# Two gated cross-attention layers, with dense and expert feed-forward blocks

A Trainium2 kernel in raw Bass, and a series of changes to it. Each change is traced through the code, then its result is given.

The kernel runs two layers over four batches of 512 tokens: each has a cross-attention part and a feed-forward part, dense with Gelu in the first layer and a shared unit plus eight routed experts in the second. The attention splits queries and keys into three bfloat16 parts, stacks them as rows of `q_op` and `k_op` together with mask, maximum and ones rows, and computes scores by matmuls that contract up to 100 of these rows. The feed-forward parts run as `Fori` loops over batches: Vector normalises into `xn`, Tensor transposes it through `T_BANK`, Scalar copies it to `xnT`, Tensor multiplies into `U_BANK` and `D_BANK`, and Vector adds the result to `x`. Five instruction streams are written by hand and ordered only by semaphores and each engine's queue. The semaphores listed in `FROM_ONE` are raised to 1 before the work starts, and the waits on them carry a leading 1.

## The inputs

The reference program's inputs, by name, type and shape:

~~~text
x: float32 [4, 512, 256]
ctx_1024: float32 [4, 512, 256]
mask_BxS2_bf1: bool [4, 512]
mask_Bx1xSxS2_if1: int32 [4, 1, 512, 512]
g_xattn: float32 [2]
g_ffn: float32 [2]
L0_xattn_Wq: float32 [256, 256]
L0_xattn_bq: float32 [256]
L0_xattn_Wk: float32 [256, 256]
L0_xattn_bk: float32 [256]
L0_xattn_Wv: float32 [256, 256]
L0_xattn_bv: float32 [256]
L0_xattn_Wp: float32 [256, 256]
L0_xattn_bp: float32 [256]
L0_ffn_w1: float32 [1024, 256]
L0_ffn_b1: float32 [1024]
L0_ffn_w2: float32 [256, 1024]
L0_ffn_b2: float32 [256]
L1_xattn_W_q: float32 [256, 256]
L1_xattn_b_q: float32 [256]
L1_xattn_W_k: float32 [256, 256]
L1_xattn_b_k: float32 [256]
L1_xattn_W_v: float32 [256, 256]
L1_xattn_b_v: float32 [256]
L1_xattn_W_o: float32 [256, 256]
L1_xattn_b_o: float32 [256]
L1_ffn_w_router: float32 [8, 256]
L1_ffn_w1_stack: float32 [8, 256, 256]
L1_ffn_w2_stack: float32 [8, 256, 256]
L1_ffn_ws1: float32 [512, 256]
L1_ffn_ws2: float32 [256, 512]
~~~

## The kernel

This version passes the check below. Parts that the changes do not touch are left out, as marked.

~~~python
from contextlib import ExitStack
import numpy as np
import concourse.bass as bass
from concourse import mybir
F32 = mybir.dt.float32
BF16 = mybir.dt.bfloat16
I32 = mybir.dt.int32
U32 = mybir.dt.uint32
U8 = mybir.dt.uint8
ALU = mybir.AluOpType
ACT = mybir.ActivationFunctionType
AX = mybir.AxisListType
P = 128
B, S, D = 4, 512, 256
HEADS, HD = 16, 16
NT = S // P
KT = D // P
HID = 1024
HT = HID // P
EXPERTS, EF, SF = 8, 256, 512
UNITS = EXPERTS + 1
EPS = 1e-5
BIG = 1e30
LOWEST = -3e38
SCALE = HD ** -0.5
VW = 32
PARTS = 6 * HD
MAX_K = PARTS + 1
ST_K = MAX_K + 3
Q_PART = [0, 1, 2, 0, 1, 0]
K_PART = [0, 0, 0, 1, 1, 2]
ITEMS = 4
READS = 2 * (3 + 6) + 1
CONSTS = 8
LN_LINKS, GATE_LINKS = 21, 20
STEPS = 16
def unit_tiles(e):
    return (SF if e == 0 else EF) // P
def unit_start(e):
    return sum(unit_tiles(j) for j in range(e))
TILES = unit_start(UNITS)
# ... lines 42 to 74 left out
def bass_flamingo(nc, d, out):
    ctx = ExitStack()
    with ctx:
        def sb(name, shape, dt=F32):
            return ctx.enter_context(nc.sbuf_tensor(name, shape, dt))
        def sem(name):
            return ctx.enter_context(nc.semaphore(name))
        x = sb("x_tok", [P, B * NT, D])
        big = sb("operands", [P, 2 * 2 * HEADS * S], BF16)
        q_op = big[:, 0:2 * HEADS * S].rearrange("p (s h n) -> p s h n", s=2, h=HEADS)
        k_op = big[:, 2 * HEADS * S:].rearrange("p (s h n) -> p s h n", s=2, h=HEADS)
        probs = sb("probs", [P, 2, 4, S])
        parts = sb("parts", [P, ITEMS, 3, S], BF16)
# ... lines 88 to 93 left out
        rest = sb("rest", [P, S])
        values = sb("values", [P, NT, HEADS, VW])
        v_tmp = sb("v_tmp", [P, 2, D])
        o_tok = sb("o_tok", [P, NT, D])
# ... lines 98 to 118 left out
        nw = sb("nw", [P, 4, NT])
        max_q = sb("max_q", [P, HEADS * NT])
        m_rest = sb("m_rest", [HEADS * NT, 2, P])
        m_parts = sb("m_parts", [HEADS * NT, 3, P], BF16)
        rec = sb("rec", [P, NT, 4])
        upd = v_tmp
# ... lines 125 to 132 left out
        ps = ctx.enter_context(nc.psum_tensor("ps", [P, 8, S], F32))
        ST_BANK, MAX_BANK, PV_BANK, A_BANK, B_BANK = (0, 1, 2), (3, 4), 5, 6, 7
# ... lines 135 to 167 left out
        A_END, B_END = [], []
        for l in range(2):
            A_END.append(max(v for e, v in a_order.items() if e[0] == l))
            B_END.append(max(v for e, v in b_order.items() if e[0] == l))
        scratch = nc.dram_tensor("qk_parts", [2 * B * ITEMS, 8, 3, HD, S], BF16, kind="Internal").ap()
        def batch(l, n):
            return l * B + n
        ff = [dict((k, sem(f"ff{l}_{k}")) for k in (
            "ln", "t_filled", "t_drained", "u_filled", "u_drained", "h_ready", "d_filled", "d_drained",
            "w_in", "w_ok", "r_filled", "g_diff", "g_exp", "gate", "x_done")) for l in range(2)]
        FROM_ONE = {"pe": ("t_filled", "d_filled"), "act": ("t_drained", "u_drained"), "dve": ("d_drained", "gate")}
        def count_from_one(eng, who):
            for l in range(2):
                for k in FROM_ONE[who]:
                    eng.sem_inc(ff[l][k], 1)
        alpha_ok = sem("alpha_ok")
        w2_sums = sem("w2_sums")
        stood = sem("stood")
        chain0, chain1 = sem("dve_chain_ff0"), sem("dve_chain_ff1")
        U_BANK, D_BANK, T_BANK, R_BANK = (0, 1, 2, 3), (4, 5), 6, 7
        fview = big[:, :].bitcast(F32)
        hid = fview[:, 0:HT * S].rearrange("p (t n) -> p t n", t=HT)
        hid_e = fview[:, 0:2 * 4 * S].rearrange("p (b t n) -> p b t n", b=2, t=4)
        w1_s = fview[:, 4096:4096 + KT * HID].rearrange("p (k n) -> p k n", k=KT)
        w2_s = fview[:, 6144:6144 + HT * D].rearrange("p (k n) -> p k n", k=HT)
        w1_n = fview[:, 8192:8192 + HT * D].rearrange("p (k n) -> p k n", k=HT)
        w1_abs = fview[:, 10240:10240 + HT * D].rearrange("p (k n) -> p k n", k=HT)
        w2_abs = fview[:, 12288:12288 + HT * D].rearrange("p (k n) -> p k n", k=HT)
        we1 = fview[:, 4096:4096 + EXPERTS * KT * EF].rearrange("p (e k n) -> p e k n", e=EXPERTS, k=KT)
        we2 = fview[:, 8192:8192 + EXPERTS * KT * D].rearrange("p (e k n) -> p e k n", e=EXPERTS, k=KT)
        ws1 = fview[:, 12288:12288 + KT * SF].rearrange("p (k n) -> p k n", k=KT)
        ws2 = fview[:, 13312:13312 + 4 * D].rearrange("p (k n) -> p k n", k=4)
        alpha1 = sb("alpha1", [P, HT])
        b1_col = sb("b1_col", [P, HT])
        alpha2 = fview[:, 14336:14336 + D]
        b2_bc = fview[:, 14336 + D:14336 + 2 * D]
# ... lines 204 to 209 left out
        hot = sb("hot", [P, 2, EXPERTS])
        gate = sb("gate", [P, NT, UNITS])
        iota_e = sb("iota_e", [P, EXPERTS])
        ones_f = sb("ones_f", [P, P])
        block = ctx.enter_context(nc.Block())
        @block.sync
        def _(sp):
            def load(dst, src, s):
                sp.dma_start(dst, src).then_inc(s, 16)
# ... lines 219 to 227 left out
            def load_ctx(dst, n, s):
                load(dst[:, :, :], d["ctxT"][n].rearrange("(k p) n -> p k n", p=P), s)
            def ctx_k_load(l, n):
                if batch(l, n):
                    pl, pn = divmod(batch(l, n) - 1, B)
                    sp.wait_ge(a_filled, a_order[(pl, "J", pn, 3)])
                load_ctx(ctx_k, n, ctxk_in)
            def ctx_v_load(l, n):
                if batch(l, n):
                    pl, pn = divmod(batch(l, n) - 1, B)
                    sp.wait_ge(b_filled, b_order[(pl, "V", pn, 1)])
                load_ctx(ctx_v, n, ctxv_in)
            def mask_loads(n):
                for j in range(4):
                    if n or j:
                        sp.wait_ge(m_stage_free, 4 * n + j)
                    src = d["mask_q"] if j < 2 else d["mask_k"]
                    h = j % 2
                    load(m_stage[:, :, :], src[n].rearrange("(t p) k -> p t k", p=P)[:, 2 * h:2 * h + 2, :],
                         mstage_in)
            def spill_parts(l, n):
                g = batch(l, n)
                for it in range(ITEMS):
                    sp.wait_ge(split_done, ITEMS * g + it + 1)
                    sp.wait_ge(mid_done, ITEMS * g + it + 1)
                    for j in range(3):
                        load(scratch[ITEMS * g + it, :, j, :, :], parts[:, it, j, :], spill[it])
            def fill_slot(l, n):
                g = batch(l, n)
                sl = g % 2
                if g >= 2:
                    sp.wait_ge(st_filled, 64 * (g - 1))
                sp.wait_ge(maskrow, g + 1)
                load(k_op[PARTS:PARTS + 1, sl, :, :], mask_row[:, :].unsqueeze(1).to_broadcast([1, HEADS, S]), slot_in[sl])
                for it in range(ITEMS):
                    sp.wait_ge(spill[it], 48 * (g + 1))
                    src, h0 = scratch[ITEMS * g + it], 8 * (it % 2)
                    if it < 2:
                        r0 = 0
                        for k in (3, 2, 1):
                            load(q_op[r0:r0 + k * HD, sl, h0:h0 + 8, :],
                                 src[:, 0:k, :, :].rearrange("h j d n -> (j d) h n"), slot_in[sl])
                            r0 += k * HD
                    else:
                        for b, j in enumerate(K_PART):
                            load(k_op[b * HD:(b + 1) * HD, sl, h0:h0 + 8, :],
                                 src[:, j, :, :].rearrange("h d n -> d h n"), slot_in[sl])
            def fill_max_rows(l, n):
                g = batch(l, n)
                sp.wait_ge(m_split, g + 1)
                for j in range(3):
                    r = MAX_K + j
                    load(q_op[r:r + 1, g % 2, :, :].rearrange("p h (t n) -> p (h t) n", n=P), m_parts[:, j, :],
                         maxrow_in[g % 2])
            def row_mask(l, n):
                g = batch(l, n)
                if g:
                    sp.wait_ge(maskrow, g)
                load(mrow8[:, :], d["mask_row"][n:n + 1, :], mrow_in)
# ... lines 287 to 296 left out
            ctx_k_load(0, 0)
            for n in range(1, B):
                load(x[:, n * NT:(n + 1) * NT, :], d["x"][n].rearrange("(t p) n -> p t n", p=P), x_in[n])
            for l in range(2):
                if l:
                    load_weights(1)
                    ctx_k_load(1, 0)
                row_mask(l, 0)
                ctx_v_load(l, 0)
                if l:
                    mask_loads(0)
                    sp.wait_ge(ff[0]["d_filled"], 1 + 2 * B)
                load(q_op[PARTS:MAX_K, :, :, :], d["ones_row"][0:1], rows_in)
                load(k_op[PARTS:ST_K, :, :, :], d["ones_row"], rows_in)
                sp.wait_ge(rows_in, 32 * (l + 1))
                spill_parts(l, 0)
                fill_slot(l, 0)
                ctx_k_load(l, 1)
                if l:
                    mask_loads(1)
                row_mask(l, 1)
                spill_parts(l, 1)
                fill_slot(l, 1)
                fill_max_rows(l, 0)
                for n in range(B):
                    if n + 1 < B:
# ... lines 323 to 333 left out
                sp.wait_ge(st_filled, 64 * B * (l + 1))
                w = ff[l]["w_in"]
                if l == 0:
                    load(w1_s, d["w1T"].rearrange("(k p) n -> p k n", p=P), w)
# ... lines 338 to 347 left out
            with sp.Fori(0, B) as n:
                sp.wait_ge(ff[1]["d_drained"], 1 + n * 2 * UNITS + 2 * UNITS)
                sp.dma_start(out[bass.ds(n, 1), :, :].rearrange("a (t p) n -> p (a t) n", p=P),
                             x[:, bass.ds(n * NT, NT), :]).then_inc(out_done, 16)
            sp.wait_ge(out_done, 16 * B)
        @block.gpsimd
        def _(pool):
# ... lines 355 to 359 left out
            def attention(l):
                for _, kind, n, k in plans[l]:
                    g = batch(l, n)
                    item = ITEMS * g + k
                    if kind == "H":
                        src = f[:, k, :] if l == 1 and k >= 2 else rotated[:, :]
                        pool.wait_ge(hi_done, item + 1)
                        if item:
                            pool.wait_ge(mid_done, item)
                            pool.wait_ge(split_done, item)
                        pool.tensor_tensor(rest[:, :], src, parts[:, k, 0, :], ALU.subtract).then_inc(rest_done, 1)
                    if kind == "D":
                        pool.wait_ge(mid_done, item + 1)
                        pool.wait_ge(rest_done, item + 1)
                        pool.tensor_tensor(parts[:, k, 2, :], rest[:, :], parts[:, k, 1, :],
                                           ALU.subtract).then_inc(split_done, 1)
            attention(0)
            attention(1)
            s = ff[1]
            with pool.Fori(0, B) as n:
                for e in range(UNITS):
                    for t in range(unit_tiles(e)):
                        o = unit_start(e) + t
                        pool.wait_ge(s["u_drained"], 1 + n * TILES + o + 1)
                        h = hid_e[:, e % 2, t, :]
                        pool.tensor_tensor(h, h, h, ALU.mult).then_inc(s["h_ready"], 1)
        @block.scalar
        def _(act):
# ... lines 388 to 390 left out
            def attention(l):
                for e in plans[l]:
                    _, kind, n, k = e
                    g = batch(l, n)
                    if kind == "T":
                        act.wait_ge(a_filled, a_order[e])
                        act.copy(xnT[:, k, :], ps[:, A_BANK, :]).then_inc(a_drained, 1)
                    if kind == "J":
                        act.wait_ge(a_filled, a_order[e])
                        if g:
                            act.wait_ge(split_done, ITEMS * (g - 1) + k + 1)
                        act.activation(f[:, k, :], ps[:, A_BANK, :], ACT.Identity,
                                       bias=bqk[:, l, k:k + 1]).then_inc(a_drained, 1)
                    if kind == "STEP":
                        G = STEPS * g + k
                        for j in range(4):
                            o = 4 * G + j
                            act.wait_ge(st_filled, o + 1)
                            if G >= 2 and j == 0:
                                act.wait_ge(pv_done, G - 1)
                            act.activation(probs[:, G % 2, j, :], ps[:, ST_BANK[o % 3], :], ACT.Exp,
                                           scale=SCALE).then_inc(exp_done, 1)
                    if kind == "E":
                        act.wait_ge(pv_done, STEPS * g + 4 * k + 4)
                        if 4 * g + k >= 2:
                            pl, pn = divmod((4 * g + k - 2) // 4, B)
                            act.wait_ge(b_filled, b_order[(pl, "OT", pn, (k - 2) % 4)])
                        act.copy(o_heads[:, k % 2, :], ps[:, PV_BANK, :]).then_inc(heads_out, 1)
                    if kind == "OF":
                        act.wait_ge(a_filled, a_order[e])
                        if g:
                            pl, pn = divmod(g - 1, B)
                            act.wait_ge(b_filled, b_order[(pl, "OP", pn, 1)])
                        act.copy(o_feat[:, k, :], ps[:, A_BANK, :]).then_inc(a_drained, 1)
            def transposed(s, n):
                for k in range(KT):
                    act.wait_ge(s["t_filled"], 1 + n * KT + k + 1)
                    act.copy(xnT[:, k, :], ps[:, T_BANK, :]).then_inc(s["t_drained"], 1)
            def gelu(n):
                s = ff[0]
                for t in range(HT):
                    act.wait_ge(s["u_filled"], n * HT + t + 1)
                    if t == 0:
                        act.wait_ge(s["d_filled"], 1 + n * 2)
                    act.activation(hid[:, t, :], ps[:, U_BANK[t % 4], :], ACT.Gelu, bias=b1_col[:, t:t + 1],
                                   scale=alpha1[:, t:t + 1]).then_inc(s["u_drained"], 1)
            attention(0)
            s = ff[0]
            act.wait_ge(s["w_in"], 16 * 5)
            act.activation(w2_abs, w2_s, ACT.Abs).then_inc(s["w_ok"], 1)
# ... lines 441 to 445 left out
            with act.Fori(0, B - 1) as n:
                gelu(n)
                transposed(s, n + 1)
            gelu(B - 1)
            attention(1)
            s = ff[1]
            transposed(s, 0)
            def rectify(n, e):
                for t in range(unit_tiles(e)):
                    o = unit_start(e) + t
                    act.wait_ge(s["u_filled"], n * TILES + o + 1)
                    if t == 0:
                        act.wait_ge(s["d_filled"], 1 + n * 2 * UNITS + max(0, 2 * (e - 1)))
                    act.activation(hid_e[:, e % 2, t, :], ps[:, U_BANK[o % 4], :],
                                   ACT.Relu).then_inc(s["u_drained"], 1)
            def second_weight(n):
                act.wait_ge(s["g_diff"], n * 1 + 1)
                act.activation(g_w[:, :, 1:2], g_w[:, :, 0:1], ACT.Exp).then_inc(s["g_exp"], 1)
            second_weight(0)
            with act.Fori(0, B - 1) as n:
                for e in range(UNITS):
                    rectify(n, e)
                transposed(s, n + 1)
                second_weight(n + 1)
            for e in range(UNITS):
                rectify(B - 1, e)
        @block.tensor
        def _(pe):
            def bank_a(e):
                if a_order[e] > 1:
                    pe.wait_ge(a_drained, a_order[e] - 1)
                return ps[:, A_BANK, :]
            def bank_b(e):
                if b_order[e] > 1:
                    pe.wait_ge(b_drained, b_order[e] - 1)
                return ps[:, B_BANK, :]
            def max_scores(g, s, qt):
                o, sl = 64 * g + 4 * s + qt, g % 2
                if s == 0 and qt == 0:
                    pe.wait_ge(slot_in[sl], 16 * READS * (g // 2 + 1))
                if o >= 2:
                    pe.wait_ge(max_drained, o - 1)
                pe.matmul(ps[:, MAX_BANK[o % 2], :], q_op[0:MAX_K, sl, s, qt * P:(qt + 1) * P],
                          k_op[0:MAX_K, sl, s, :], start=True, stop=True).then_inc(max_filled, 1)
            def scores(l, g, s, j):
                o, sl, h, kt = 64 * g + 4 * s + j, g % 2, 4 * (s // 4) + j, s % 4
# ... lines 492 to 495 left out
                if o >= 3:
                    pe.wait_ge(exp_done, o - 2)
                mm = pe.matmul(ps[:, ST_BANK[o % 3], :], k_op[0:ST_K, sl, h, kt * P:(kt + 1) * P],
                               q_op[0:ST_K, sl, h, :], start=True, stop=(l == 0))
                if l:
                    mm = pe.matmul(ps[:, ST_BANK[o % 3], :], ident_b[:, :], m_add_k[:, g % 3, kt, :],
# ... lines 502 to 514 left out
            def attention(l):
                for e in plans[l]:
# ... lines 517 to 549 left out
                    if kind == "M":
                        bank = bank_b(e)
                        pe.wait_ge(max_drained, 64 * (g + 1))
                        pe.transpose(bank[0:HEADS * NT, 0:P], max_q[:, :], ident[:, :]).then_inc(b_filled, 1)
                    if kind == "V":
                        bank = bank_b(e)
# ... lines 556 to 599 left out
                                mm = pe.matmul(bank[:, t * D:(t + 1) * D], o_feat[:, c, tok:tok + P],
                                               w_att[:, 3, c, :], start=(c == 0), stop=(c == KT - 1))
                        mm.then_inc(b_filled, 1)
            def leave_attention(l):
                pe.wait_ge(a_drained, A_END[l])
                pe.wait_ge(b_drained, B_END[l])
                pe.wait_ge(exp_done, 64 * B * (l + 1))
                pe.wait_ge(max_drained, 64 * B * (l + 1))
                pe.wait_ge(heads_out, 4 * B * (l + 1))
            def tokens(s, n):
                pe.wait_ge(s["ln"], n * 1 + 1)
                for k in range(KT):
                    pe.wait_ge(s["t_drained"], 1 + n * KT + k)
                    for t in range(NT):
                        mm = pe.transpose(ps[:, T_BANK, t * P:(t + 1) * P], xn[:, t, k * P:(k + 1) * P], ident[:, :])
                    mm.then_inc(s["t_filled"], 1)
            def up0(n):
                s = ff[0]
                pe.wait_ge(s["t_drained"], 1 + n * KT + KT)
                for t in range(HT):
                    pe.wait_ge(s["u_drained"], 1 + n * HT + max(0, t - 3))
                    for c in range(KT):
                        mm = pe.matmul(ps[:, U_BANK[t % 4], :], w1_s[:, c, t * P:(t + 1) * P], xnT[:, c, :],
                                       start=(c == 0), stop=(c == KT - 1))
                    mm.then_inc(s["u_filled"], 1)
            def down0(n):
                s = ff[0]
                pe.wait_ge(s["u_drained"], 1 + n * HT + HT)
                for half in range(2):
                    pe.wait_ge(s["d_drained"], 1 + n * 2)
                    for t in range(2):
                        tok = (2 * half + t) * P
                        for c in range(HT):
                            mm = pe.matmul(ps[:, D_BANK[half], t * D:(t + 1) * D], hid[:, c, tok:tok + P],
                                           w2_s[:, c, :], start=(c == 0), stop=(c == HT - 1))
                    mm.then_inc(s["d_filled"], 1)
            count_from_one(pe, "pe")
            pe.wait_ge(const_in, 16 * CONSTS)
            pe.wait_ge(const_ok, 4)
            attention(0)
            leave_attention(0)
            s = ff[0]
            pe.wait_ge(s["w_ok"], 1)
            for c in range(HT):
                mm = pe.matmul(ps[:, D_BANK[0], 0:D], ones_f[:, :], w2_abs[:, c, :], start=(c == 0), stop=(c == HT - 1))
            mm.then_inc(w2_sums, 1)
            tokens(s, 0)
            pe.wait_ge(s["w_ok"], 3)
            pe.wait_ge(alpha_ok, 2)
            with pe.Fori(0, B - 1) as n:
                up0(n)
                tokens(s, n + 1)
                down0(n)
            up0(B - 1)
            down0(B - 1)
            pe.wait_ge(s["u_drained"], 1 + HT * B)
            pe.wait_ge(s["d_drained"], 1 + 2 * B)
            pe.wait_ge(s["t_drained"], 1 + KT * B)
            attention(1)
            leave_attention(1)
            s = ff[1]
            def route(n):
                pe.wait_ge(s["t_drained"], 1 + n * KT + KT)
                pe.wait_ge(s["gate"], 1 + n * 1)
                for t in range(NT):
                    for c in range(KT):
                        mm = pe.matmul(ps[:, R_BANK, t * EXPERTS:(t + 1) * EXPERTS], xnT[:, c, t * P:(t + 1) * P],
                                       w_rt[:, c, :], start=(c == 0), stop=(c == KT - 1))
                mm.then_inc(s["r_filled"], 1)
            def up1(n, e):
                for t in range(unit_tiles(e)):
                    o = unit_start(e) + t
                    pe.wait_ge(s["u_drained"], 1 + n * TILES + max(0, o - 3))
                    for c in range(KT):
                        w = ws1[:, c, t * P:(t + 1) * P] if e == 0 else we1[:, e - 1, c, t * P:(t + 1) * P]
                        mm = pe.matmul(ps[:, U_BANK[o % 4], :], w, xnT[:, c, :], start=(c == 0), stop=(c == KT - 1))
                    mm.then_inc(s["u_filled"], 1)
            def down1(n, e):
                pe.wait_ge(s["h_ready"], n * TILES + unit_start(e) + unit_tiles(e))
                for half in range(2):
                    pe.wait_ge(s["d_drained"], 1 + n * 2 * UNITS + max(0, 2 * e + half - 1))
                    for t in range(2):
                        tok, last = (2 * half + t) * P, unit_tiles(e) - 1
                        for c in range(unit_tiles(e)):
                            w = ws2[:, c, :] if e == 0 else we2[:, e - 1, c, :]
                            mm = pe.matmul(ps[:, D_BANK[half], t * D:(t + 1) * D], hid_e[:, e % 2, c, tok:tok + P],
                                           w, start=(c == 0), stop=(c == last))
                    mm.then_inc(s["d_filled"], 1)
            tokens(s, 0)
            pe.wait_ge(s["w_in"], 16 * 5)
            route(0)
            def experts(n, last):
                up1(n, 0)
                for e in range(1, UNITS):
                    up1(n, e)
                    down1(n, e - 1)
                if not last:
                    tokens(s, n + 1)
                    route(n + 1)
                down1(n, UNITS - 1)
            with pe.Fori(0, B - 1) as n:
                experts(n, False)
            experts(B - 1, True)
        @block.vector
        def _(dve):
            links = [0]
            def link(ins):
                links[0] += 1
                ins.then_inc(chain, 1)
                dve.wait_ge(chain, links[0])
            def stand():
                dve.sem_inc(stood, 1)
            def layer_norm(rows, count):
                for t in range(NT):
                    last = dve.bn_stats(stats[:, t, :], rows[:, t, :])
                count(last)
                stand()
                for t in range(NT):
                    last = dve.bn_aggr(mv[:, t, :], stats[:, t, :])
                count(last)
                v, y, a = nw[:, 0, :], nw[:, 1, :], nw[:, 2, :]
                count(dve.tensor_scalar(v, mv[:, :, 1], EPS, None, ALU.add))
                count(dve.tensor_scalar(nw[:, 3, :].bitcast(I32), v.bitcast(I32), 1, None, ALU.arith_shift_right))
                count(dve.tensor_scalar(y.bitcast(I32), nw[:, 3, :].bitcast(I32), -1.0, float(0x5F3759DF),
                                        ALU.mult, ALU.add))
                for _ in range(4):
                    count(dve.tensor_tensor(a, y, y, ALU.mult))
                    count(dve.tensor_tensor(a, a, v, ALU.mult))
                    count(dve.tensor_scalar(a, a, -0.5, 1.5, ALU.mult, ALU.add))
                    count(dve.tensor_tensor(y, y, a, ALU.mult))
                for t in range(NT):
                    last = dve.tensor_scalar(xn[:, t, :], rows[:, t, :], mv[:, t, 0:1], nw[:, 1, t:t + 1],
                                             ALU.subtract, ALU.mult)
                return last
            def attention(l):
                for e in plans[l]:
                    _, kind, n, k = e
                    g = batch(l, n)
                    item = ITEMS * g + k
                    if kind == "LN":
                        if l == 0:
                            dve.wait_ge(x_in[n], 16)
                        else:
                            dve.wait_ge(ff[0]["x_done"], 2 * n + 2)
                        if n:
                            dve.wait_ge(a_filled, a_order[(l, "T", n - 1, 1)])
                        elif l:
                            dve.wait_ge(ff[0]["t_filled"], 1 + KT * B)
                        layer_norm(x[:, n * NT:(n + 1) * NT, :], link).then_inc(ln_done, 1)
                    if kind == "C":
                        mask_batch(e, n)
                    if kind == "R":
                        dve.wait_ge(b_filled, b_order[e])
                        if item:
                            dve.wait_ge(rest_done, item)
                        dve.tensor_tensor(rot_tmp, ps[:, B_BANK, :], sin_t, ALU.mult).then_inc(b_drained, 1)
                        link(dve.tensor_tensor(rotated[:, :], f[:, k, :], cos_t, ALU.mult))
                        dve.wait_ge(b_drained, b_order[e])
                        link(dve.tensor_tensor(rotated[:, :], rotated[:, :], rot_tmp, ALU.add))
                    if kind == "H":
# ... lines 760 to 778 left out
                    if kind == "M":
                        dve.wait_ge(b_filled, b_order[e])
                        if g:
                            dve.wait_ge(maxrow_in[(g - 1) % 2], 48 * ((g - 1) // 2 + 1))
                        dve.tensor_scalar(m_rest[:, 0, :], ps[0:HEADS * NT, B_BANK, 0:P], -1.0, None,
                                          ALU.mult).then_inc(b_drained, 1)
                        dve.wait_ge(b_drained, b_order[e])
# ... lines 786 to 791 left out
                    if kind == "V":
# ... lines 793 to 798 left out
                        for t in range(2):
                            tile = 2 * k + t
                            on = key_on[:, n * NT + tile:n * NT + tile + 1] if l == 0 else 1.0
                            dve.tensor_scalar(values[:, tile, :, 0:HD], v_tmp[:, t, :].rearrange("p (h c) -> p h c", h=HEADS),
                                              on, None, ALU.mult)
                            last = dve.tensor_scalar(values[:, tile, :, HD:HD + 1], ones_f[:, 0:HEADS].unsqueeze(2),
                                                     on, None, ALU.mult)
                        if k:
# ... lines 807 to 831 left out
            def key_mask_row(l, g):
                dve.wait_ge(mrow_in, 16 * (g + 1))
                if g:
                    dve.wait_ge(slot_in[(g - 1) % 2], 16 * READS * ((g - 1) // 2 + 1))
                ops = (-1.0, BIG, ALU.add, ALU.mult) if l == 0 else (0.0, None, ALU.mult)
                dve.tensor_scalar(mask_row[:, :], mrow8[:, :], *ops).then_inc(maskrow, 1)
            def mask_batch(e, n):
                for h in range(2):
                    dve.wait_ge(mstage_in, 16 * (4 * n + h + 1))
                    dve.tensor_scalar(m_on[:, 2 * h:2 * h + 2, :], m_stage[:, :, :], 0.0, None,
                                      ALU.not_equal).then_inc(m_stage_free, 1)
                dve.wait_ge(m_stage_free, 4 * n + 2)
                link(dve.tensor_reduce(row_any[:, 0, :], m_on[:, :, :], AX.X, ALU.max))
                link(dve.tensor_scalar(row_any[:, 1, :], row_any[:, 0, :], BIG, None, ALU.mult))
                for t in range(NT):
                    last = dve.tensor_scalar(m_add_q[:, n % 2, t, :], m_on[:, t, :], -1.0, row_any[:, 1, t:t + 1],
                                             ALU.add, ALU.mult)
                link(last)
                for h in range(2):
                    dve.wait_ge(mstage_in, 16 * (4 * n + 2 + h + 1))
                    last = dve.tensor_scalar(m_on[:, 2 * h:2 * h + 2, :], m_stage[:, :, :], 0.0, None,
                                             ALU.not_equal).then_inc(m_stage_free, 1)
                dve.wait_ge(m_stage_free, 4 * n + 4)
                dve.wait_ge(b_filled, b_order[e])
                dve.tensor_scalar(any_bc, ps[:, B_BANK, :], 1.0, None, ALU.min).then_inc(b_drained, 1)
                dve.wait_ge(b_drained, b_order[e])
                link(dve.tensor_scalar(any_big, any_bc, BIG, None, ALU.mult))
                for t in range(NT):
                    last = dve.scalar_tensor_tensor(m_add_k[:, (B + n) % 3, t, :], m_on[:, t, :], -1.0, any_big,
                                                    ALU.add, ALU.mult)
                last.then_inc(m_ready, 1)
            def row_max(l, g, h, qt):
# ... lines 864 to 869 left out
                if l == 0:
                    dve.tensor_reduce(to, bank, AX.X, ALU.max).then_inc(max_drained, 1)
                else:
                    dve.wait_ge(max_drained, o)
                    dve.tensor_tensor_reduce(junk, bank, m_add_q[:, (g - B) % 2, qt, :], 1.0, LOWEST,
                                             ALU.add, ALU.max, to).then_inc(max_drained, 1)
            count_from_one(dve, "dve")
            dve.wait_ge(const_in, 16 * CONSTS)
            dve.wait_ge(const_ok, 4)
            link(dve.tensor_copy(key_on[:, :], km8[:, :]))
            dve.wait_ge(gate_ok, 1)
            link(dve.tensor_scalar(tok_gate[:, :], key_on[:, :], tanhg[:, 0:1], None, ALU.mult))
            attention(0)
            def ff_norm(s, l, n, count):
                dve.wait_ge(x_upd, n * 2 + 2 + 2 * B * l)
                dve.wait_ge(s["t_filled"], 1 + n * KT)
                layer_norm(x[:, bass.ds(n * NT, NT), :], count).then_inc(s["ln"], 1)
            s = ff[0]
            dve.wait_ge(a_filled, A_END[0])
            ff_norm(s, 0, 0, link)
            dve.wait_ge(s["w_in"], 16 * 5)
            link(dve.tensor_reduce(alpha1[:, :], w1_n, AX.X, ALU.add, apply_absolute_value=True))
            dve.tensor_scalar(alpha1[:, :], alpha1[:, :], 1.0 / D, None, ALU.mult).then_inc(alpha_ok, 1)
            dve.wait_ge(w2_sums, 1)
            dve.tensor_scalar(alpha2[:, :], ps[:, D_BANK[0], 0:D], 1.0 / HID, None, ALU.mult).then_inc(alpha_ok, 1)
            dve.wait_ge(alpha_ok, 2)
            def looped(sem_, per, n, start):
                made = [start]
                def count(ins):
                    made[0] += 1
                    ins.then_inc(sem_, 1)
                    dve.wait_ge(sem_, n * per + made[0])
                return count
            def output0(n, count):
                for half in range(2):
                    dve.wait_ge(s["d_filled"], 1 + n * 2 + half + 1)
                    dve.tensor_tensor(upd[:, :, :], ps[:, D_BANK[half], :].rearrange("p (t n) -> p t n", t=2),
                                      alpha2[:, :].unsqueeze(1).to_broadcast([P, 2, D]), ALU.mult).then_inc(s["d_drained"], 1)
                    dve.wait_ge(s["d_drained"], 1 + n * 2 + half + 1)
                    count(dve.tensor_tensor(upd[:, :, :], upd[:, :, :], b2_bc[:, :].unsqueeze(1).to_broadcast([P, 2, D]),
                                            ALU.add))
                    rows = x[:, bass.ds(n * NT + 2 * half, 2), :]
                    dve.scalar_tensor_tensor(rows, upd[:, :, :], tanhg[:, 2:3], rows, ALU.mult,
                                             ALU.add).then_inc(s["x_done"], 1)
                    dve.wait_ge(s["x_done"], n * 2 + half + 1)
            PER0 = LN_LINKS + 2
            with dve.Fori(0, B - 1) as n:
                c = looped(chain0, PER0, n, 0)
                ff_norm(s, 0, n + 1, c)
                output0(n, c)
            output0(B - 1, looped(chain0, PER0, B - 1, 0))
            attention(1)
            s = ff[1]
            def gating(n, count):
                dve.wait_ge(s["r_filled"], n * 1 + 1)
                count(dve.tensor_copy(logit[:, :, :], ps[:, R_BANK, 0:NT * EXPERTS].rearrange("p (t n) -> p t n", t=NT)))
                stand()
                for t in range(NT):
                    last = dve.max(top[:, t, :], logit[:, t, :])
                count(last)
                stand()
# ... lines 931 to 934 left out
                dve.tensor_tensor(g_w[:, :, 0:1], top[:, :, 1:2], top[:, :, 0:1], ALU.subtract).then_inc(s["g_diff"], 1)
                dve.wait_ge(s["g_exp"], n * 1 + 1)
                count(dve.tensor_scalar(g_w[:, :, 2:3], g_w[:, :, 1:2], 1.0, None, ALU.add))
                count(dve.reciprocal(g_w[:, :, 2:3], g_w[:, :, 2:3]))
                count(dve.tensor_scalar(g_w[:, :, 2:3], g_w[:, :, 2:3], tanhg[:, 3:4], None, ALU.mult))
                count(dve.tensor_tensor(g_w[:, :, 3:4], g_w[:, :, 1:2], g_w[:, :, 2:3], ALU.mult))
                for t in range(NT):
                    count(dve.tensor_scalar(hot[:, 0, :], iota_e[:, :], top_f[:, t, 0:1], g_w[:, t, 2:3], ALU.is_equal, ALU.mult))
                    count(dve.tensor_scalar(hot[:, 1, :], iota_e[:, :], top_f[:, t, 1:2], g_w[:, t, 3:4], ALU.is_equal, ALU.mult))
                    count(dve.tensor_tensor(gate[:, t, 1:UNITS], hot[:, 0, :], hot[:, 1, :], ALU.add))
                    last = dve.tensor_scalar(gate[:, t, 0:1], ones_f[:, 0:1], tanhg[:, 3:4], None, ALU.mult)
                last.then_inc(s["gate"], 1)
                dve.wait_ge(s["gate"], 1 + n * 1 + 1)
            def output1(n, e):
                for half in range(2):
                    u = 2 * e + half
                    dve.wait_ge(s["d_filled"], 1 + n * 2 * UNITS + u + 1)
                    dve.wait_ge(s["d_drained"], 1 + n * 2 * UNITS + u)
                    for t in range(2):
                        rows = x[:, bass.ds(n * NT + 2 * half + t, 1), :]
                        last = dve.scalar_tensor_tensor(rows, ps[:, D_BANK[half], t * D:(t + 1) * D].unsqueeze(1),
                                                        gate[:, 2 * half + t, e:e + 1], rows, ALU.mult, ALU.add)
                    last.then_inc(s["d_drained"], 1)
            PER1 = LN_LINKS + GATE_LINKS
            dve.wait_ge(a_filled, A_END[1])
            ff_norm(s, 1, 0, link)
            gating(0, link)
            with dve.Fori(0, B - 1) as n:
                c = looped(chain1, PER1, n, 0)
                for e in range(UNITS):
                    output1(n, e)
                    if e == 2:
                        ff_norm(s, 1, n + 1, c)
                gating(n + 1, c)
            for e in range(UNITS):
                output1(B - 1, e)
def tables_of_shape():
    from ml_dtypes import bfloat16
    inv = (1.0 / np.float32(10000.0) ** (np.arange(0, HD, 2, dtype=np.float32) / np.float32(HD))).astype(np.float32)
    angle = np.outer(np.arange(S, dtype=np.float32), inv).astype(np.float32)
    angle = np.concatenate([angle, angle], axis=1)
    rot = np.zeros((P, P), np.float32)
    for m in range(P):
        low = m % HD < HD // 2
        rot[m + HD // 2 if low else m - HD // 2, m] = -1.0 if low else 1.0
    return {
        "ident": np.eye(P, dtype=np.float32), "rot": rot,
        "cosT": np.tile(np.cos(angle).T, (P // HD, 1)).astype(np.float32),
        "sinT": np.tile(np.sin(angle).T, (P // HD, 1)).astype(np.float32),
        "iota": np.arange(EXPERTS, dtype=np.float32),
        "ones_row": np.ones((4, 2 * HEADS * S), bfloat16),
    }
def kernel(x, ctx_1024, mask_BxS2_bf1, mask_Bx1xSxS2_if1, g_xattn, g_ffn,
           L0_xattn_Wq, L0_xattn_bq, L0_xattn_Wk, L0_xattn_bk, L0_xattn_Wv, L0_xattn_bv, L0_xattn_Wp, L0_xattn_bp,
           L0_ffn_w1, L0_ffn_b1, L0_ffn_w2, L0_ffn_b2,
           L1_xattn_W_q, L1_xattn_b_q, L1_xattn_W_k, L1_xattn_b_k, L1_xattn_W_v, L1_xattn_b_v, L1_xattn_W_o, L1_xattn_b_o,
           L1_ffn_w_router, L1_ffn_w1_stack, L1_ffn_w2_stack, L1_ffn_ws1, L1_ffn_ws2):
    import concourse.bacc as bacc
    from concourse.bass_utils import run_bass_kernel_spmd
    A = np.asarray
    key_mask = A(mask_BxS2_bf1).view(np.uint8)
    pair_mask = A(mask_Bx1xSxS2_if1)[:, 0]
    arrays = {
        "x": A(x), "ctxT": A(ctx_1024).transpose(0, 2, 1), "g_xattn": A(g_xattn), "g_ffn": A(g_ffn),
        "mask_col": key_mask.reshape(B * NT, P).T, "mask_row": key_mask,
        "mask_q": pair_mask, "mask_k": pair_mask.transpose(0, 2, 1),
        "l0_wq": A(L0_xattn_Wq).T, "l0_wk": A(L0_xattn_Wk).T, "l0_wv": A(L0_xattn_Wv).T, "l0_wo": A(L0_xattn_Wp).T,
        "l0_bqk": np.concatenate([A(L0_xattn_bq).reshape(KT, P), A(L0_xattn_bk).reshape(KT, P)]).T,
        "l0_bv": A(L0_xattn_bv), "l0_bo": A(L0_xattn_bp),
        "l1_wq": A(L1_xattn_W_q), "l1_wk": A(L1_xattn_W_k), "l1_wv": A(L1_xattn_W_v), "l1_wo": A(L1_xattn_W_o),
        "l1_bqk": np.concatenate([A(L1_xattn_b_q).reshape(KT, P), A(L1_xattn_b_k).reshape(KT, P)]).T,
        "l1_bv": A(L1_xattn_b_v), "l1_bo": A(L1_xattn_b_o),
        "w1": A(L0_ffn_w1), "w1T": A(L0_ffn_w1).T, "b1": A(L0_ffn_b1).reshape(HT, P).T, "w2T": A(L0_ffn_w2).T, "b2": A(L0_ffn_b2),
        "w_router": A(L1_ffn_w_router).T, "we1T": A(L1_ffn_w1_stack).transpose(0, 2, 1),
        "we2T": A(L1_ffn_w2_stack).transpose(0, 2, 1), "ws1T": A(L1_ffn_ws1).T, "ws2T": A(L1_ffn_ws2).T,
        **tables_of_shape(),
    }
    arrays = {name: np.ascontiguousarray(a) for name, a in arrays.items()}
    nc = bacc.Bacc("TRN2", target_bir_lowering=False, num_devices=1)
    d = {name: nc.dram_tensor(f"in_{name}", a.shape, mybir.dt.from_np(a.dtype), kind="ExternalInput").ap()
         for name, a in arrays.items()}
    out = nc.dram_tensor("out", [B, S, D], F32, kind="ExternalOutput").ap()
    bass_flamingo(nc, d, out)
    r = run_bass_kernel_spmd(nc, [{f"in_{name}": a for name, a in arrays.items()}], core_ids=[0])
    return r.results[0]["out"]
~~~

## The check

Each version is built for the chip and then run in the instruction-level simulator with its race detector on. The run must end, and the outputs must be finite and agree with the reference within bounds. A version can fail by a data race (a PSUM bank conflict among them), a semaphore race, a deadlock, NaN or inf, wrong values, a read of memory that it has not written, or a refusal by the build. The simulator fills memory that was never written with NaN and refuses most reads of bytes that still belong to an earlier tile.

## Change 1, to the kernel above

~~~diff
--- before.py
+++ after.py
@@ -6,6 +6,7 @@
 BF16 = mybir.dt.bfloat16
 I32 = mybir.dt.int32
 U32 = mybir.dt.uint32
+U16 = mybir.dt.uint16
 U8 = mybir.dt.uint8
 ALU = mybir.AluOpType
 ACT = mybir.ActivationFunctionType
@@ -306,8 +307,8 @@
                 if l:
                     mask_loads(0)
                     sp.wait_ge(ff[0]["d_filled"], 1 + 2 * B)
-                load(q_op[PARTS:MAX_K, :, :, :], d["ones_row"][0:1], rows_in)
-                load(k_op[PARTS:ST_K, :, :, :], d["ones_row"], rows_in)
+                load(q_op[PARTS:MAX_K, :, :, :].bitcast(U16), d["ones_row"][0:1], rows_in)
+                load(k_op[PARTS:ST_K, :, :, :].bitcast(U16), d["ones_row"], rows_in)
                 sp.wait_ge(rows_in, 32 * (l + 1))
                 spill_parts(l, 0)
                 fill_slot(l, 0)
@@ -969,7 +970,6 @@
             for e in range(UNITS):
                 output1(B - 1, e)
 def tables_of_shape():
-    from ml_dtypes import bfloat16
     inv = (1.0 / np.float32(10000.0) ** (np.arange(0, HD, 2, dtype=np.float32) / np.float32(HD))).astype(np.float32)
     angle = np.outer(np.arange(S, dtype=np.float32), inv).astype(np.float32)
     angle = np.concatenate([angle, angle], axis=1)
@@ -982,7 +982,7 @@
         "cosT": np.tile(np.cos(angle).T, (P // HD, 1)).astype(np.float32),
         "sinT": np.tile(np.sin(angle).T, (P // HD, 1)).astype(np.float32),
         "iota": np.arange(EXPERTS, dtype=np.float32),
-        "ones_row": np.ones((4, 2 * HEADS * S), bfloat16),
+        "ones_row": np.full((4, 2 * HEADS * S), 0x3F80, np.uint16)
     }
 def kernel(x, ctx_1024, mask_BxS2_bf1, mask_Bx1xSxS2_if1, g_xattn, g_ffn,
            L0_xattn_Wq, L0_xattn_bq, L0_xattn_Wk, L0_xattn_bk, L0_xattn_Wv, L0_xattn_bv, L0_xattn_Wp, L0_xattn_bp,
~~~

The change supplies `ones_row` as uint16 words of value 0x3F80 and views the `q_op` and `k_op` row destinations as U16 for the two loads. Two things are to be checked: whether `bitcast(U16)` on the sliced four-dimensional views keeps their shape, offset and partition rows, and whether each loaded 16-bit word reads back as bfloat16 1.0 in the score matmuls.

`PARTS` is 96, `MAX_K` 97 and `ST_K` 100, so the first load writes partition 96 of `q_op` and the second writes partitions 96 to 99 of `k_op`. A row holds 2 × 16 × 512 = 16384 elements, the length of a row of `ones_row`, which has four rows. BF16 and U16 both take 2 bytes, so the view rescales no dimension, step or offset: the shapes stay [1, 2, 16, 512] and [4, 2, 16, 512]. The same bytes are written, and the two loads still give `rows_in` 32 per layer.

`mybir.dt.from_np(a.dtype)` makes the DRAM tensor uint16, equal to the destination view, so the sync queue copies without a cast. The Trainium skill, page "DMA: Bandwidth & Descriptors", allows a cast only from GpSimd.

The word 0x3F80 has sign 0, exponent 127 and mantissa 0, which is 1.0 in bfloat16. Only the load destinations carry U16; `max_scores` and `scores` slice `q_op` and `k_op`, views of the BF16 tensor `big`, and read 1.0 wherever these ones still stand; row 96 of `k_op` is overwritten with the mask by `fill_slot`, as before.

Verdict: it passes the check.

Result: the version passed the check.

## Change 2, on top of change 1

~~~diff
--- before.py
+++ after.py
@@ -883,7 +883,7 @@
             attention(0)
             def ff_norm(s, l, n, count):
                 dve.wait_ge(x_upd, n * 2 + 2 + 2 * B * l)
-                dve.wait_ge(s["t_filled"], 1 + n * KT)
+                dve.wait_ge(s["t_filled"], n * KT)
                 layer_norm(x[:, bass.ds(n * NT, NT), :], count).then_inc(s["ln"], 1)
             s = ff[0]
             dve.wait_ge(a_filled, A_END[0])
@@ -903,10 +903,10 @@
                 return count
             def output0(n, count):
                 for half in range(2):
-                    dve.wait_ge(s["d_filled"], 1 + n * 2 + half + 1)
+                    dve.wait_ge(s["d_filled"], n * 2 + half + 1)
                     dve.tensor_tensor(upd[:, :, :], ps[:, D_BANK[half], :].rearrange("p (t n) -> p t n", t=2),
                                       alpha2[:, :].unsqueeze(1).to_broadcast([P, 2, D]), ALU.mult).then_inc(s["d_drained"], 1)
-                    dve.wait_ge(s["d_drained"], 1 + n * 2 + half + 1)
+                    dve.wait_ge(s["d_drained"], n * 2 + half + 1)
                     count(dve.tensor_tensor(upd[:, :, :], upd[:, :, :], b2_bc[:, :].unsqueeze(1).to_broadcast([P, 2, D]),
                                             ALU.add))
                     rows = x[:, bass.ds(n * NT + 2 * half, 2), :]
@@ -945,7 +945,7 @@
                     count(dve.tensor_tensor(gate[:, t, 1:UNITS], hot[:, 0, :], hot[:, 1, :], ALU.add))
                     last = dve.tensor_scalar(gate[:, t, 0:1], ones_f[:, 0:1], tanhg[:, 3:4], None, ALU.mult)
                 last.then_inc(s["gate"], 1)
-                dve.wait_ge(s["gate"], 1 + n * 1 + 1)
+                dve.wait_ge(s["gate"], n * 1 + 1)
             def output1(n, e):
                 for half in range(2):
                     u = 2 * e + half
~~~

The change removes the leading 1 from the Vector engine's waits on `t_filled` in `ff_norm`, on `d_filled` and `d_drained` in `output0`, and on `gate` in `gating`. Two things are to be checked: whether `output0` reads each half of `D_BANK` only after `down0` has filled it, and whether `ff_norm` rewrites `xn` only after every transpose of the previous batch has read it.

`count_from_one(pe, "pe")` raises `t_filled` and `d_filled` to 1 before any work. For n = 0 and half = 0, `output0` now waits for `d_filled` ≥ 1, which that start already meets; `down0(0)` brings it to 2 with its first half. The read of `D_BANK[0]` is therefore not held, which is a fault. It is not the first one met, because the loop body has `ff_norm(s, 0, n + 1, c)` in front of `output0(n, c)` on the in-order Vector queue.

`tokens(s, 0)` transposes `xn[:, t, 0:128]` for four t and raises `t_filled` to 2, then transposes columns 128 to 255 and raises it to 3. The second group itself waits for `t_drained` ≥ 2.

In the first trip `ff_norm` serves batch 1 and waits for `t_filled` ≥ 1 * 2 = 2, so only the first group is covered. The chain semaphore inside `layer_norm` counts Vector's own instructions. Its last loop writes all 256 columns of `xn[:, 0, :]` while the second group may still have to read columns 128 to 255: a race on `xn`.

Verdict: it fails with a data race.

Result: the version failed with a data race.

~~~text
RaceCondition: Single-core race (core 0)
WRITE(xn) without proper synchronization with prior op READ(xn) which is PE instruction #1025, but this WRITE is only synchronized with PE instructions through #1024.
Prior Instruction I-4408 :  PE Matmult wait:S[ff0_t_drained]>=2 out=[dt.float32@ps_set+3072:[[4096, 128], [1, 128]]] in=[dt.float32@ident_set:[[128, 128], [1, 128]], dt.float32@xn_set+128:[[1024, 128], [1, 128]]] start_tensor_calc=True stop_tensor_calc=True is_transpose=True tile_size=(128, 128) tile_position=(0, 0) 
[cut]
~~~

## Change 3, on top of change 1

~~~diff
--- before.py
+++ after.py
@@ -653,15 +653,15 @@
                 down0(n)
             up0(B - 1)
             down0(B - 1)
-            pe.wait_ge(s["u_drained"], 1 + HT * B)
-            pe.wait_ge(s["d_drained"], 1 + 2 * B)
-            pe.wait_ge(s["t_drained"], 1 + KT * B)
+            pe.wait_ge(s["u_drained"], HT * B)
+            pe.wait_ge(s["d_drained"], 2 * B)
+            pe.wait_ge(s["t_drained"], KT * B)
             attention(1)
             leave_attention(1)
             s = ff[1]
             def route(n):
-                pe.wait_ge(s["t_drained"], 1 + n * KT + KT)
-                pe.wait_ge(s["gate"], 1 + n * 1)
+                pe.wait_ge(s["t_drained"], n * KT + KT)
+                pe.wait_ge(s["gate"], n * 1)
                 for t in range(NT):
                     for c in range(KT):
                         mm = pe.matmul(ps[:, R_BANK, t * EXPERTS:(t + 1) * EXPERTS], xnT[:, c, t * P:(t + 1) * P],
@@ -670,7 +670,7 @@
             def up1(n, e):
                 for t in range(unit_tiles(e)):
                     o = unit_start(e) + t
-                    pe.wait_ge(s["u_drained"], 1 + n * TILES + max(0, o - 3))
+                    pe.wait_ge(s["u_drained"], n * TILES + max(0, o - 3))
                     for c in range(KT):
                         w = ws1[:, c, t * P:(t + 1) * P] if e == 0 else we1[:, e - 1, c, t * P:(t + 1) * P]
                         mm = pe.matmul(ps[:, U_BANK[o % 4], :], w, xnT[:, c, :], start=(c == 0), stop=(c == KT - 1))
~~~

The change removes the leading 1 from Tensor engine waits on the drain semaphores before `attention(1)`, on `t_drained` and `gate` in `route`, and on `u_drained` in `up1`. Two things are to be checked: whether `up1` overwrites a `U_BANK` only after `rectify` has read its previous tile, and whether `route` reads `xnT` only after `transposed` has written both its chunks.

`U_BANK` has four banks, so tile o of `up1` reuses the bank of tile o − 4. `FROM_ONE` lists `u_drained` under Scalar, so it starts at 1, and `rectify` of tile 0 brings it to 2. Tile 4 at n = 0 now waits for max(0, 4 − 3) = 1, which the start meets, so bank 0 is unprotected. That fault is met later: `route(0)` stands before the loop on Tensor, and `transposed(s, 0)` stands before every `rectify` on Scalar.

`transposed(s, 0)` copies chunk 0 and raises `t_drained` from 1 to 2, then copies chunk 1 after `t_filled` ≥ 3 and raises it to 3. `route(0)` now waits for 0 * 2 + 2 = 2, the count after chunk 0 alone, and for `gate` ≥ 0.

Tensor passes through `route(0)` into `up1(0, 0)`, whose first wait asks for 0. Its c = 1 matmul for tile 0 reads `xnT[:, 1, :]`. Scalar's copy into `xnT[:, 1, :]` waits only for the transposes, so nothing orders that write against these reads: a race on `xnT`.

Verdict: it fails with a data race.

Result: the version failed with a data race.

~~~text
RaceCondition: Single-core race (core 0)
WRITE(xnT) without proper synchronization with prior op READ(xnT) which is PE instruction #2530, but this WRITE is only synchronized with PE instructions through #2520.
Prior Instruction I-6637 :  PE Matmult out=[dt.float32@ps_set:[[4096, 128], [1, 512]]] in=[dt.float32@xnT_set+512:[[1024, 128], [1, 512]], dt.float32@operands_set+12800:[[16384, 128], [1, 128]]] start_tensor_calc=False stop_tensor_calc=True tile_size=(128, 128) tile_position=(0, 0)  update:S[ff1_u_filled]++1
Current Instruction I-2421 : ACT TensorCopy wait:S[ff1_t_filled]>=3 out=[dt.float32@xnT_set+512:[[1024, 128], [1, 512]]] in=[dt.float32@ps_set+3072:[[4096, 128], [1, 512]]]  update:S[ff1_t_drained]++1
~~~

## Change 4, to the kernel above

~~~diff
--- before.py
+++ after.py
@@ -652,15 +652,15 @@
                 down0(n)
             up0(B - 1)
             down0(B - 1)
-            pe.wait_ge(s["u_drained"], 1 + HT * B)
-            pe.wait_ge(s["d_drained"], 1 + 2 * B)
-            pe.wait_ge(s["t_drained"], 1 + KT * B)
+            pe.wait_ge(s["u_drained"], HT * B)
+            pe.wait_ge(s["d_drained"], 2 * B)
+            pe.wait_ge(s["t_drained"], KT * B)
             attention(1)
             leave_attention(1)
             s = ff[1]
             def route(n):
-                pe.wait_ge(s["t_drained"], 1 + n * KT + KT)
-                pe.wait_ge(s["gate"], 1 + n * 1)
+                pe.wait_ge(s["t_drained"], n * KT + KT)
+                pe.wait_ge(s["gate"], n * 1)
                 for t in range(NT):
                     for c in range(KT):
                         mm = pe.matmul(ps[:, R_BANK, t * EXPERTS:(t + 1) * EXPERTS], xnT[:, c, t * P:(t + 1) * P],
~~~

The change removes the leading 1 from the Tensor engine's three drain waits before `attention(1)` and from the `t_drained` and `gate` waits in `route`. Two things are to be checked: whether `route` reads `xnT` only after `transposed` has written both chunks for that batch, and whether `attention(1)` writes the banks of `D_BANK` only after the last `output0` has read them.

`t_drained` starts at 1, being listed in `FROM_ONE` under Scalar; `transposed(s, 0)` makes it 2 after chunk 0 and 3 after chunk 1. `route(0)` now waits for 0 * 2 + 2 = 2 and `gate` ≥ 0, so chunk 1 is not covered. Tensor runs on into `up1(0, 0)`, where `u_drained` ≥ 1 holds from the start, and its c = 1 matmul for tile 0 reads `xnT[:, 1, :]`. The copy into `xnT[:, 1, :]` waits only for `t_filled` ≥ 3, raised before those matmuls. Write and reads are unordered: a race on `xnT`.

`D_BANK` is banks 4 and 5. `d_drained` ≥ 8 comes with half 0 of `output0(3)`, which frees bank 4; half 1, in bank 5, gives 9. Vector itself waits for that 9 in `output0` before its `attention(1)`. Bank 5 is `PV_BANK` there, and its products need layer 1 scores, whose operands `fill_slot(1, 0)` loads after `maskrow` ≥ 5, raised by Vector's `key_mask_row` for that batch. That place holds, and the failure is the one on `xnT`.

Verdict: it fails with a data race.

Result: the version failed with a data race.

~~~text
RaceCondition: Single-core race (core 0)
WRITE(xnT) without proper synchronization with prior op READ(xnT) which is PE instruction #2530, but this WRITE is only synchronized with PE instructions through #2520.
Prior Instruction I-6639 :  PE Matmult out=[dt.float32@ps_set:[[4096, 128], [1, 512]]] in=[dt.float32@xnT_set+512:[[1024, 128], [1, 512]], dt.float32@operands_set+12800:[[16384, 128], [1, 128]]] start_tensor_calc=False stop_tensor_calc=True tile_size=(128, 128) tile_position=(0, 0)  update:S[ff1_u_filled]++1
Current Instruction I-2421 : ACT TensorCopy wait:S[ff1_t_filled]>=3 out=[dt.float32@xnT_set+512:[[1024, 128], [1, 512]]] in=[dt.float32@ps_set+3072:[[4096, 128], [1, 512]]]  update:S[ff1_t_drained]++1
~~~
